# Larger share of edge-row loads on the SP and ACT queues, rows split into 16 padded parts, and t stored in halves

A Trainium2 kernel in raw Bass, reviewed for correctness before it was run.

## The reference

~~~python
import numpy as np
import jax
import jax.numpy as jnp
def _softmax(x, axis=-1):
    return jax.nn.softmax(x, axis=axis)
def _gelu(x):
    return jax.nn.gelu(x, approximate=True)
def _silu(x):
    return jax.nn.silu(x)
def _sigmoid(x):
    return jax.nn.sigmoid(x)
def _layernorm(x, axis=-1, eps=1e-05):
    m = jnp.mean(x, axis=axis, keepdims=True)
    v = jnp.var(x, axis=axis, keepdims=True)
    return (x - m) / jnp.sqrt(v + eps)
def _scatter_add(tgt, idx, src, axis=0):
    return tgt.at[idx].add(src)
def _segment_sum(src, seg, n):
    return jax.ops.segment_sum(src, seg, n)
kernel_name = 'mk_gnn_preln_d1_gnn_r8_3d1fe4'
def setup_inputs(seed: int=0):
    np.random.seed(seed)
    _w = jnp.asarray
    def _rec_inputs():
        import jax
        import jax.numpy as jnp
        _gk = jax.random.key(seed)
        x = -0.0002117 + 1 * jax.random.normal(jax.random.fold_in(_gk, 1), (12500, 256), jnp.float32)
        src = jax.random.randint(jax.random.fold_in(_gk, 2), (200000,), 0, 12500, jnp.int32)
        dst = jax.random.randint(jax.random.fold_in(_gk, 3), (200000,), 0, 12500, jnp.int32)
        _o = jnp.argsort(dst, stable=True)
        src = src[_o]
        dst = dst[_o]
        return (x, src, dst)
    x, src, dst = _rec_inputs()
    def _L0_gnn_setup():
        import jax, jax.numpy as jnp
        import numpy as np
        N = 12500
        D = 256
        E = 37500
        BN_EPS = 1e-05
        def _batchnorm(x, gamma, beta):
            mean = jnp.mean(x, axis=0)
            var = jnp.var(x, axis=0)
            return (x - mean) * jax.lax.rsqrt(var + BN_EPS) * gamma + beta
        key = jax.random.key(seed)
        ks = jax.random.split(key, 8)
        h = jax.random.normal(ks[0], (N, D), dtype=jnp.float32)
        edge_index = jax.random.randint(ks[1], (2, E), 0, N, dtype=jnp.int64)
        W1 = jax.random.normal(ks[2], (D, 2 * D), dtype=jnp.float32) / np.sqrt(D)
        b1 = jnp.zeros((2 * D,), dtype=jnp.float32)
        g1 = jnp.ones((2 * D,), dtype=jnp.float32)
        bt1 = jnp.zeros((2 * D,), dtype=jnp.float32)
        W2 = jax.random.normal(ks[3], (2 * D, D), dtype=jnp.float32) / np.sqrt(2 * D)
        b2 = jnp.zeros((D,), dtype=jnp.float32)
        g2 = jnp.ones((D,), dtype=jnp.float32)
        bt2 = jnp.zeros((D,), dtype=jnp.float32)
        eps_gin = jnp.zeros((), dtype=jnp.float32)
        return {'h': h, 'edge_index': edge_index, 'W1': W1, 'b1': b1, 'g1': g1, 'bt1': bt1, 'W2': W2, 'b2': b2, 'g2': g2, 'bt2': bt2, 'eps_gin': eps_gin}
    _L0_gnn_all = _L0_gnn_setup()
    _L0_gnn_in = {k: v for k, v in _L0_gnn_all.items() if k in ('W1', 'b1', 'g1', 'bt1', 'W2', 'b2', 'g2', 'bt2', 'eps_gin')}
    del _L0_gnn_all
    return {'x': x, 'src': src, 'dst': dst, 'L0_gnn_W1': _L0_gnn_in['W1'], 'L0_gnn_b1': _L0_gnn_in['b1'], 'L0_gnn_g1': _L0_gnn_in['g1'], 'L0_gnn_bt1': _L0_gnn_in['bt1'], 'L0_gnn_W2': _L0_gnn_in['W2'], 'L0_gnn_b2': _L0_gnn_in['b2'], 'L0_gnn_g2': _L0_gnn_in['g2'], 'L0_gnn_bt2': _L0_gnn_in['bt2'], 'L0_gnn_eps_gin': _L0_gnn_in['eps_gin']}
def reference(x, src, dst, L0_gnn_W1, L0_gnn_b1, L0_gnn_g1, L0_gnn_bt1, L0_gnn_W2, L0_gnn_b2, L0_gnn_g2, L0_gnn_bt2, L0_gnn_eps_gin):
    import jax
    import jax.numpy as jnp
    def _L0_gnn_ref(h, edge_index, W1, b1, g1, bt1, W2, b2, g2, bt2, eps_gin):
        import jax, jax.numpy as jnp
        import numpy as np
        N = 12500
        D = 256
        E = 37500
        BN_EPS = 1e-05
        def _batchnorm(x, gamma, beta):
            mean = jnp.mean(x, axis=0)
            var = jnp.var(x, axis=0)
            return (x - mean) * jax.lax.rsqrt(var + BN_EPS) * gamma + beta
        src, dst = (edge_index[0], edge_index[1])
        agg = jax.ops.segment_sum(h[src], dst, num_segments=N)
        z = (1.0 + eps_gin) * h + agg
        t = jnp.dot(z, W1) + b1
        t = jax.nn.relu(_batchnorm(t, g1, bt1))
        conv_out = jnp.dot(t, W2) + b2
        out = jax.nn.relu(_batchnorm(conv_out + h, g2, bt2))
        return out
    edge_index = jnp.stack([src, dst])
    h = jnp.maximum(_layernorm(x, axis=-1), 0.0)
    x = x + _L0_gnn_ref(h, edge_index, L0_gnn_W1, L0_gnn_b1, L0_gnn_g1, L0_gnn_bt1, L0_gnn_W2, L0_gnn_b2, L0_gnn_g2, L0_gnn_bt2, L0_gnn_eps_gin)
    return x
_drawn_inputs = setup_inputs
def setup_inputs(seed=0):
    import zlib
    import numpy as np
    out = dict(_drawn_inputs(seed))
    spreads = {'L0_gnn_b1': (0.0, 0.8),
     'L0_gnn_g1': (1.0, 0.2),
     'L0_gnn_bt1': (0.0, 0.302),
     'L0_gnn_b2': (0.0, 0.8),
     'L0_gnn_g2': (1.0, 0.2),
     'L0_gnn_bt2': (0.0, 0.1)}
    factors = {}
    for name, (base, spread) in spreads.items():
        noise = np.random.default_rng([zlib.crc32(name.encode()), seed]).standard_normal(out[name].shape)
        drawn = base * np.exp(spread * noise) if base else spread * noise
        out[name] = jnp.asarray(drawn.astype(out[name].dtype))
    for name, factor in factors.items():
        out[name] = (out[name] * factor).astype(out[name].dtype)
    return out
~~~

## The kernel before

This version passed the check below.

Parts that the change does not touch are left out, as marked.

~~~python
import concourse.bass as bass
from concourse import mybir
from contextlib import ExitStack
P = 128
D = 256
F = 512
DB, FB = D // P, F // P
GT = 8
PG = 2
SLOTS = GT * PG
RG = 4
W = 96
HALF = (W - 1) / 2
LN_EPS = BN_EPS = 1e-5
BANK = 512
Q = 4
QN = Q * P
TB = 3
XU = 8
XW = Q * D
X_FIRST = 4
X_EARLY = 16
SP_EIGHTHS = 12
ACT_EIGHTHS = 7
H_FROM = 30
H_NODES = 14
HB = 4
COPIES_FROM = H_FROM + 3
BASES = 8
LAST = 4
HALF_G = GT // 2
ROW_BUFS = 3
PIECE = 16
AT_ONCE = 32
QUAD = 4
ROW_BYTES = 4 * D
def ceil(a, b):
    return -(-a // b)
def build(nc, x, src, dst, W1, b1, g1, bt1, W2, b2, g2, bt2, eps_gin, out):
    f32, i32 = mybir.dt.float32, mybir.dt.int32
    ALU = mybir.AluOpType
    ACT = mybir.ActivationFunctionType
    X = mybir.AxisListType.X
    N, E = x.shape[0], src.shape[0]
    NI = ceil(E, P * SLOTS)
    NT = ceil(N, P)
    assert NI == NT and NI >= 4 and N % 4 == 0 and NI * PG <= BANK
    LASTN = N - P * (NT - 1)
    NG, NE = NI * PG, NI * SLOTS
    TILES = ceil(E, P)
    assert ceil(TILES, GT) == NG
    EB = ceil(NE, P)
    FULLB = E // (P * P)
    RROWS = E // P - FULLB * P
    REDGE = E % P
    NZ = NT * P + W
    GW = max(w for w in range(1, BANK + 1) if N % w == 0)
    NW = N // GW
    NQF, NQ = N // QN, ceil(N, QN)
    TAILN = N - NQF * QN
    assert NT % Q == 2 and TAILN == P + LASTN
    ctx = ExitStack()
    with ctx:
        def sb(name, shape, dt=f32):
            return ctx.enter_context(nc.sbuf_tensor(name, shape, dt))
        def sem(name):
            return ctx.enter_context(nc.semaphore(name))
        at_dram = nc.dram_tensor("row_at", (EB, P, P), i32, kind="Internal").ap()
        x_bytes = x.rearrange("n d -> (n d)").bitcast(mybir.dt.uint8)
        h_dram = nc.dram_tensor("h_rows", (N, D), f32, kind="Internal").ap()
        h_bytes = h_dram.rearrange("n d -> (n d)").bitcast(mybir.dt.uint8)
        H_ACT = H_FROM - 1
        def eighths(q, n):
            return q * n // 8
        per_tile = P // PIECE
        sp_groups = []
        while True:
            done = ceil(8 * per_tile * (len(sp_groups) + 1), SP_EIGHTHS)
# ... lines 79 to 81 left out
        SP_X = len(sp_groups)
# ... lines 83 to 93 left out
        t_dram = nc.dram_tensor("t_T", (NQ, P, FB, QN), f32, kind="Internal").ap()
# ... lines 95 to 97 left out
        WORK = 7 * XW
        ONCE = [n_early, n_w1, n_sel, n_tb, n_zt, D]
        MAIN = [WORK, sum(ONCE), 2 * EB * P + NE, 3 * GT * D]
        AHEAD2 = NQF - 1
        U_AT = X_EARLY * XW
        X_AFTER_T = (WORK + sum(ONCE[:3])) // XW
        TIN_AT = sum(MAIN[:3]) + GT * D
# ... lines 105 to 139 left out
        first_i = early_[0:SLOTS, 0:P].bitcast(i32)
        first_f = early_[0:SLOTS, P:2 * P]
        row0 = early_[:, 2 * P:3 * P]
        base_f = early_[:, 384:384 + NG]
        sched = early_[:, 384 + NG:384 + 2 * NG].bitcast(i32)
        iota_w = sb("iota_w", [P, W])
        ident = sb("ident", [P, P])
        prm = early_[0:18, 384 + 2 * NG:384 + 2 * NG + P]
        prmT = sb("prmT", [P, 18])
        b1T, g1T, bt1T = prmT[:, 0:4], prmT[:, 4:8], prmT[:, 8:12]
# ... lines 150 to 152 left out
        flag_f = sb("flag_f", [1, 1])
        flag = sb("flag", [1, 1], i32)
        st = sb("st", [P, 2, GT, 6])
        mv = sb("mv", [P, 2, GT, 2])
# ... lines 157 to 165 left out
        zt = [a.rearrange("p (f n) -> p f n", n=QN) for a in (piece[4], tables[:, EB * P:EB * P + n_zt])]
        tb = piece[3].rearrange("p (f n) -> p f n", n=QN)
        tb_last = tables[:, 0:FB * TAILN].rearrange("p (f n) -> p f n", n=TAILN)
        win_sb = [a[0:W, :] for a in after_rows[0:2]]
        W1s = piece[1].rearrange("p (k n) -> p k n", n=F)
        assert COPIES_FROM % 2 == 1 and COPIES_FROM > max(H_ACT, 2 * H_NODES + 2, NQ + 2)
        W2s = sb("W2s", [P, FB, D])
        st1 = piece[0][:, 0:FB * NQ * 6].rearrange("p (f s) -> p f s", f=FB)
        x_tail = aggT[:, :, 0:QN]
        rl = [W2s.rearrange("p f d -> p (f d)").rearrange("p (f n) -> p f n", n=QN),
              sb("rl_odd", [P, DB, QN])]
        last1 = sb("last1", [P, FB, 15])
        last2 = sb("last2", [P, DB, 3 + 6 * (NQ - AHEAD2)])
        rl_odd = rl[1].rearrange("p f n -> p (f n)")
        sp_rows = [rl_odd[:, b * D:(b + 1) * D] for b in range(ROW_BUFS)]
        sp_at = [rl_odd[0:1, ROW_BUFS * D + b * P:ROW_BUFS * D + (b + 1) * P].bitcast(i32) for b in (0, 1)]
        w2_early = W2s.rearrange("p f d -> p (f d)")
        act_rows = [w2_early[:, b * D:(b + 1) * D] for b in range(ROW_BUFS)]
        act_at = [w2_early[0:1, ROW_BUFS * D + b * P:ROW_BUFS * D + (b + 1) * P].bitcast(i32) for b in (0, 1)]
        mv1 = sb("mv1", [P, FB, 2])
        sc1 = sb("sc1", [P, FB])
        sh1 = sb("sh1", [P, FB])
        tmp1 = sb("tmp1", [P, FB])
        mv2 = sb("mv2", [P, DB, 2])
        sc2 = sb("sc2", [P, DB])
        sh2 = sb("sh2", [P, DB])
        tmp2 = sb("tmp2", [P, DB])
        ps = ctx.enter_context(nc.psum_tensor("ps", [P, 8, BANK], f32))
        win_ps = [ps[0:W, b, 0:D] for b in (0, 1)]
        winT_ps = ps[:, 2, 0:DB * W].rearrange("p (f w) -> p f w", w=W)
        hT_ps, hT_last = (a.rearrange("p (f n) -> p f n", n=P) for a in (ps[:, 3, 0:D], ps[:, 7, P:P + D]))
# ... lines 197 to 212 left out
        s_tabf, s_tr, s_trc = ([sem(f"{a}_{b}") for b in ("src", "dst")] for a in ("s_tabf", "s_tr", "s_trc"))
        s_base, s_pre, s_flagT, s_flag = sem("s_base"), sem("s_pre"), sem("s_flagT"), sem("s_flag")
        s_gd, s_gi, s_gr, s_gs, s_gh, s_gm, s_gp, s_gv, s_gq, s_gend = (
            sem(n) for n in ("s_gd", "s_gi", "s_gr", "s_gs", "s_gh", "s_gm", "s_gp", "s_gv", "s_gq", "s_gend"))
        s_idx0, s_idx = sem("s_idx0"), sem("s_idx")
        s_rows = [sem(f"s_rows{r}") for r in range(RG)]
        s_half = [[sem(f"s_half{g}_{h}") for h in (0, 1)] for g in range(LAST)]
        s_sprows = [sem(f"s_sprows{b}") for b in range(ROW_BUFS)]
        s_actrows = [sem(f"s_actrows{b}") for b in range(ROW_BUFS)]
        s_actat = [sem(f"s_actat{b}") for b in (0, 1)]
        s_spat = [sem(f"s_spat{b}") for b in (0, 1)]
# ... lines 224 to 231 left out
        s_ev, s_wT = sem("s_ev"), sem("s_wT")
        s_xbn, s_xmv, s_xsd, s_xrs, s_xst, s_hx, s_hT, s_hTc, s_zt, s_t, s_tb, s_tst, s_td = (
            sem(n) for n in ("s_xbn", "s_xmv", "s_xsd", "s_xrs", "s_xst", "s_hx", "s_hT", "s_hTc", "s_zt",
                             "s_t", "s_tb", "s_tst", "s_td"))
        s_td_full, s_td_tail = sem("s_td_full"), sem("s_td_tail")
        s_part1, s_part2 = sem("s_part1"), sem("s_part2")
        s_bn1, s_bn2, s_root1, s_root2 = sem("s_bn1"), sem("s_bn2"), sem("s_root1"), sem("s_root2")
# ... lines 239 to 243 left out
        NTR = ceil(EB, 4)
        ZW = D
        ZV = 20 * ZW
        ZA = [ZV, ZV + NZ // 4, ZV + NZ * 5 // 12, NZ]
        def wait_apart(eng, s, value):
            eng.wait_ge(s, value)
            eng.sem_inc(s_apart, 1)
        def sp_tile(g, k):
            return g in sp_groups and k == GT - 1
        def act_tile(g, k):
            return g in act_groups and k == GT - 2
        def half_rows(g, k):
            return s_half[g - NG + LAST][k // HALF_G]
        def pool_tiles(g):
            return sum(not sp_tile(g, k) and not act_tile(g, k) for k in range(tiles_of(g)))
        def slot(g):
            return 4 if g % RG == 1 and g >= H_FROM else g % RG
        def rows_of(g, k):
            if sp_tile(g, k):
                return sp_rows[sp_groups.index(g) % ROW_BUFS]
            if act_tile(g, k):
                return act_rows[act_groups.index(g) % ROW_BUFS]
            return rows[slot(g)][:, k, :]
        def row_pieces(first, end, tiles):
            return [divmod(n, P // PIECE) for n in range(first, min(end, tiles * P // PIECE))]
        def batch_rows(b):
            return P if b < NQF else TAILN // 4
        def batch_parts(b):
            return row_parts(batch_rows(b))
        def batch_count(b):
            return 16 * sum(len(batch_parts(j)) for j in range(b % HB, b + 1, HB))
        def batch_nodes(a, b, first, end):
            return a[b * QN + 4 * first:b * QN + 4 * end, :].rearrange("(p j) d -> p j d", j=4)
        NQUAD = (NT - H_NODES) // QUAD
        def quad_count(k):
            return 16 * (k // 2 + 1 + (k == NQUAD - 1))
        def quad_tile(c):
            k, j = divmod(c - H_NODES, QUAD)
            return quads[k % 2][:, j, :]
        def wait_h(eng):
            for b in range(NQ - HB, NQ):
                wait_apart(eng, s_hd[b % HB], batch_count(b))
        def wait_rows(eng, g):
            eng.wait_ge(s_rows[g % RG], 16 * sum(pool_tiles(j) for j in range(g % RG, g + 1, RG)))
            if g in sp_groups:
                j = sp_groups.index(g)
                eng.wait_ge(s_sprows[j % ROW_BUFS], 16 * P * (j // ROW_BUFS + 1))
            if g in act_groups:
                j = act_groups.index(g)
                eng.wait_ge(s_actrows[j % ROW_BUFS], 16 * P * (j // ROW_BUFS + 1))
        def tiles_of(g):
            return min(GT, TILES - g * GT)
        TAB_LOADS = 16 * (bool(FULLB) + bool(RROWS) + bool(REDGE))
        def at_least(i, least):
            return not isinstance(i, int) or i >= least
        def over(eng, first, n, body):
            for i in range(min(first, n)):
# ... lines 301 to 327 left out
        def _(sp):
# ... lines 329 to 335 left out
            for n, a in ((1, dst), (0, src)):
                at = FULLB * P * P
                if RROWS:
                    sp.dma_start(tab_i[n][0:RROWS, FULLB, :], a[at:at + RROWS * P].rearrange("(p e) -> p e", e=P)
                                 ).then_inc(s_tab[n], 16)
                if REDGE:
                    at += RROWS * P
                    sp.dma_start(tab_i[n][RROWS:RROWS + 1, FULLB, 0:REDGE], a[at:E].rearrange("(p e) -> p e", p=1)
                                 ).then_inc(s_tab[n], 16)
            r = 0
# ... lines 346 to 353 left out
            def load_node_tile(c, n=P):
                if c == 1:
                    sp.wait_ge(s_add, 1)
                if c >= 2:
                    sp.wait_ge(s_hx, c - 1)
                sp.dma_start(xt[c % 2][0:n, :], x[bass.ds(c * P, n), :]).then_inc(s_xt[c % 2], 16)
            def load_quad(k):
                if k >= 2:
                    sp.wait_ge(s_hT, H_NODES + QUAD * (k - 1))
                first = H_NODES + QUAD * k
                n = QUAD if k < NQUAD - 1 else QUAD - 1
                sp.dma_start(quads[k % 2][:, 0:n, :],
                             h_dram[first * P:(first + n) * P, :].rearrange("(j p) d -> p j d", p=P)
                             ).then_inc(s_quad[k % 2], 16)
                if n < QUAD:
                    sp.dma_start(quad_tile(NT - 1)[0:LASTN, :], h_dram[N - LASTN:N, :]).then_inc(s_quad[k % 2], 16)
            def store_t(q):
                sp.wait_ge(s_tb, FB * (q + 1))
                if q < NQF:
                    sp.dma_start(t_dram[q, :, :, :], tb[:, :, :]).then_inc(s_td if q < NQF - 1 else s_td_full, 16)
                else:
                    sp.dma_start(t_dram[q, :, :, 0:TAILN], tb_last[:, :, :]).then_inc(s_td_tail, 16)
            def load_x(i):
                k, r = i % XU, i // XU
                if r:
                    sp.wait_ge(s_x[k], x_loaded(i - XU))
                q, n = last_order(i)
                for a, b in row_parts(n):
                    sp.dma_start(x_place(i)[a:b, :, :],
                                 x[q * QN + 4 * a:q * QN + 4 * b, :].rearrange("(p b k) d -> p b (k d)", b=2, k=2)
                                 ).then_inc(s_x[k], 16)
            def load_at(j):
                b, p = divmod(sp_groups[j] * GT + GT - 1, P)
                sp.dma_start(sp_at[j % 2], at_dram[b, p:p + 1, :]).then_inc(s_spat[j % 2], 16)
            row_regs = []
            def load_rows(j, m):
                if m == 0:
                    if j + 1 < len(sp_groups):
                        load_at(j + 1)
                    if j >= ROW_BUFS:
                        sp.wait_ge(s_agg, sp_groups[j - ROW_BUFS] + 1)
                    sp.wait_ge(s_spat[j % 2], 16 * (j // 2 + 1))
                if m * PIECE % AT_ONCE == 0:
                    regs = [sp.alloc_register(f"row{j}_{m}_{k}") for k in range(AT_ONCE)]
                    sp.reg_load(regs, sp_at[j % 2][0:1, m * PIECE:m * PIECE + AT_ONCE])
                    row_regs.extend(regs)
                for k in range(PIECE):
                    e = m * PIECE + k
                    reg = row_regs.pop(0)
                    at = sp.snap(reg, donate=True, min_val=0, max_val=(N - 1) * ROW_BYTES)
                    a = x_bytes if j < SP_X else h_bytes
                    sp.dma_start(sp_rows[j % ROW_BUFS][e:e + 1, :].bitcast(mybir.dt.uint8),
                                 a[bass.ds(at, ROW_BYTES)].rearrange("(p e) -> p e", p=1)
                                 ).then_inc(s_sprows[j % ROW_BUFS], 16)
                    sp.free_register(reg)
            sp.wait_ge(s_at, 1)
            sp.dma_start(at_dram.rearrange("b p e -> p b e"), tab_i[0]).then_inc(s_atd, 16)
            def pieces_of_pass(c):
                if c < H_NODES:
                    return row_pieces(eighths(SP_EIGHTHS, c), eighths(SP_EIGHTHS, c + 1), SP_X)
                c -= H_NODES
                return [(SP_X + j, m) for j, m in row_pieces(eighths(SP_EIGHTHS, c), eighths(SP_EIGHTHS, c + 1),
                                                            len(sp_groups) - SP_X)]
            def load_t(q, k, r, n=QN):
                if at_least(q, 2):
                    sp.wait_ge(s_u, FB * (q - 1))
                sp.dma_start(tin[:, k % 2, :, 0:n],
                             t_dram[bass.ds(q, 1), :, :, 0:n].rearrange("c p f n -> p (c f) n")
                             ).then_inc(s_tin[k % 2], 16)
            T_AHEAD = 2
            for c in range(NT):
                if c == NT - 1:
                    store_t(NQF - 2)
                if c < H_NODES:
                    load_node_tile(c)
                elif c == H_NODES:
                    wait_h(sp)
                    load_quad(0)
                    load_quad(1)
                elif (c - H_NODES) % QUAD == 2 and (c - H_NODES) // QUAD + 2 < NQUAD + 1:
                    k = (c - H_NODES) // QUAD + 1
                    if k >= 2:
                        load_quad(k)
                if 2 * Q < c < NT - 1 and c % Q == 1:
                    q = (c - 2 * Q - 1) // Q
                    if q == NQF - 3:
                        sp.wait_ge(s_td, 16 * q)
                        load_t(0, 0, 0)
                    store_t(q)
                if c == 0:
                    sp.wait_ge(s_trc[0], NTR)
                    sp.wait_ge(s_trc[1], NTR)
                    for b in (2, 3):
                        sp.dma_start(hb[b], batch_nodes(x, b, 0, P)).then_inc(s_pl[b], 16)
                    sp.wait_ge(s_atd, 16)
                    load_at(0)
                for j, m in pieces_of_pass(c):
                    load_rows(j, m)
            sp.wait_ge(s_agg, act_groups[-1] + 1)
            sp.dma_start(W2s[:, :, :], W2.rearrange("(k p) n -> p k n", p=P)).then_inc(s_w, 16)
            sp.wait_ge(s_add, NG)
            sp.wait_ge(s_hT, NT)
            load_t(1, 1, 0)
            store_t(NQF - 1)
            for q in range(X_FIRST):
                load_x(q)
            store_t(NQF)
            sp.wait_ge(s_td, 16 * (NQF - 1))
            sp.wait_ge(s_bn1, 1)
            for q in range(NQF):
                if q == NQF - 1:
                    sp.wait_ge(s_td_full, 16)
                if q >= T_AHEAD:
                    load_t(q, q, 0)
                if X_FIRST + q == X_AFTER_T:
                    sp.wait_ge(s_td_full, 16)
                    sp.wait_ge(s_td_tail, 16)
                if X_FIRST + q < min(X_EARLY, NQF):
                    load_x(X_FIRST + q)
            sp.wait_ge(s_td_tail, 16)
            load_t(NQF, NQF, 0, TAILN)
            last = [NQ - 1 - (NQ - 1 - b) % 2 for b in (0, 1)]
            at_u = U_AT // XW
            in_1, in_0 = ceil(TIN_AT + FB * QN, XW), (U_AT + 2 * FB * QN) // XW
# ... lines 478 to 484 left out
            sp.wait_ge(s_rl, 2 * DB)
            load_x(NQ - 1)
            def store_out(i):
                sp.wait_ge(s_sum, i + 1)
                q, n = last_order(i)
                for a, b in row_parts(n):
                    sp.dma_start(out[q * QN + 4 * a:q * QN + 4 * b, :].rearrange("(p b k) d -> p b (k d)", b=2, k=2),
                                 x_place(i)[a:b, :, :]).then_inc(s_o, 16)
            for i in range(NQ - 1):
                store_out(i)
            q, n = last_order(NQ - 1)
            for b in (0, 1):
                sp.wait_ge(s_sum, NQ + b)
                sp.dma_start(out[q * QN:q * QN + 4 * n, :].rearrange("(p b k) d -> p b (k d)", b=2, k=2)[:, b, :],
                             x_place(NQ - 1)[:, b, :]).then_inc(s_o, 16)
            sp.wait_ge(s_o, 16 * (2 + sum(len(row_parts(last_order(i)[1])) for i in range(NQ - 1))))
        @block.gpsimd
        def _(pool):
# ... lines 503 to 512 left out
            def gather(g):
# ... lines 514 to 521 left out
                for k in range(tiles_of(g)):
# ... lines 523 to 530 left out
                    nc.gpsimd.indirect_dma_start(
                        out=rows[slot(g)][:, k, :], out_offset=None, in_=(x if g < H_FROM else h_dram)[:, :],
                        in_offset=bass.IndirectOffsetOnAxis(ap=at, axis=0)
                        ).then_inc(s_rows[g % RG] if g < NG - LAST else half_rows(g, k), 16)
            for g in range(RG):
                gather(g)
            pool.wait_ge(s_flag, 1)
            ok = pool.value_load(flag[0:1, 0:1], min_val=0, max_val=1)
            with pool.If(ok < 1):
                nc.gpsimd.iota(g_iota, pattern=[[1, GW]], base=0, channel_multiplier=0,
                               allow_small_or_imprecise_dtypes=True).then_inc(s_iota, 1)
                with pool.Fori(0, TILES) as t:
                    wait_apart(pool, s_gi, t + 1)
                    nc.gpsimd.indirect_dma_start(
                        out=g_row, out_offset=None, in_=x[:, :],
                        in_offset=bass.IndirectOffsetOnAxis(ap=g_idx, axis=0)).then_inc(s_gr, 16)
            for g in range(RG, NG):
                gather(g)
        @block.vector
        def _(dve):
            V = nc.vector
            def partial_moments(rows_of, stats, s_stats):
                for r, o in zip(rows_of, stats):
                    last = V.bn_stats(o, r)
# ... lines 555 to 635 left out
            own(V.tensor_reduce(flag_f[:, :], flag_ps, X, ALU.min))
            V.tensor_scalar(flag[:, :], flag_f[:, :], HALF, None, ALU.is_ge).then_inc(s_flag, 1)
            V.tensor_copy(prmT[:, :], prm_ps).then_inc(s_par, 1)
            V.tensor_scalar(eps1[:, :], eps1[:, :], 1.0, None, ALU.add).then_inc(s_par, 1)
            dve.wait_ge(s_par, done[0] + 2)
            V.tensor_copy(base_i[:, :], misc_ps[0:1, 0:NG]).then_inc(s_pre, 1)
            dve.wait_ge(s_flag, 1)
            ok = dve.value_load(flag[0:1, 0:1], min_val=0, max_val=1)
            dve.wait_ge(s_zero, 4)
            dve.wait_ge(s_pre, 2)
            with dve.If(ok < 1):
                dve.wait_ge(s_iota, 3)
                V.memset(g_nb, 0.0).then_inc(s_gd, 1)
                with dve.Fori(0, TILES) as t:
                    own = t * (4 + 2 * NW) + 1
                    dve.wait_ge(s_gd, own)
                    V.tensor_copy(g_idx, src_i[:, bass.ds(t, 1)]).then_inc(s_gi, 1)
                    V.tensor_copy(g_dst, dst_f[:, bass.ds(t, 1)]).then_inc(s_gd, 1)
                    dve.wait_ge(s_gr, 16 * t + 16)
                    V.bn_stats(g_stat, g_row).then_inc(s_gd, 1)
# ... lines 656 to 663 left out
                    with dve.Fori(0, NW) as w:
# ... lines 665 to 671 left out
                        V.tensor_tensor(z, z, g_ps[:, :, 0:GW], ALU.add).then_inc(s_gd, 1)
                V.memset(base_i[:, :], NT * P).then_inc(s_gend, 1)
                dve.wait_ge(s_gend, 1)
                dve.wait_ge(s_gd, TILES * (4 + 2 * NW) + 1)
# ... lines 676 to 706 left out
            def z_tile(c):
# ... lines 708 to 712 left out
                hT = hT_ps if c < NT - 1 else hT_last
                V.scalar_tensor_tensor(zt[q % 2][:, :, at:at + n], hT[:, :, 0:n], eps1[:, 0:1],
                                       aggT[:, :, c * P:c * P + n], ALU.mult, ALU.add).then_inc(s_zt, 1)
            def t_stats(q, m):
                dve.wait_ge(s_tb, FB * q + m + 1)
                t = tb if q < NQF else tb_last
                at = 3 + 6 * (q - NQF + 1)
                o = st1[:, m, q * 6:q * 6 + 6] if q < NQF - 1 else last1[:, m, at:at + 6]
                V.bn_stats(o, t[:, m, :]).then_inc(s_tst, 1)
            def statistics_batch(b):
# ... lines 723 to 740 left out
                V.tensor_scalar(last_[:, :, 2], last_[:, :, 2], float(chunks_ * QN), None, ALU.mult).then_inc(s_part, 1)
            def h_step(g):
                q, m = divmod(g - 2 * PG * Q, PG * Q)
                if m < FB:
                    t_stats(q, m)
                add_window(g - 4)
                dve.wait_ge(s_agg, g - 1)
                V.tensor_copy(win_sb[g % 2], win_ps[g % 2]).then_inc(s_ev, 1)
                q, m = divmod(g - 2 * PG * Q + 1, PG * Q)
                if m < FB:
                    dve.wait_ge(s_t, FB * q + m + 1)
                    if m == 0:
                        dve.wait_ge(s_td, 16 * q)
                    V.tensor_scalar(tb[:, m, :], t_ps[(FB * q + m) % TB][:, 0:QN], b1T[:, m:m + 1], None, ALU.add
                                    ).then_inc(s_tb, 1)
                dve.wait_ge(s_add, g - 3)
                V.tensor_tensor(sel[:, g % 2, :, :],
                                rel[:, g * GT:(g + 1) * GT].unsqueeze(2).to_broadcast([P, GT, W]),
                                iota_ps.unsqueeze(1).to_broadcast([P, GT, W]), ALU.is_equal).then_inc(s_sel, 1)
                if g % 2 == 1:
                    c = (g - 7) // 2
                    z, at = aggT[:, :, c * P:(c + 1) * P], c % Q * P
                    dve.wait_ge(s_hT, c + 1)
                    V.scalar_tensor_tensor(zt[c // Q % 2][:, :, at:at + P], hT_ps, eps1[:, 0:1], z, ALU.mult, ALU.add
                                           ).then_inc(s_zt, 1)
                    dve.wait_ge(s_zt, c + 1)
                    V.tensor_copy(z, hT_ps).then_inc(s_hTc, 1)
            def step(g):
                if 2 <= g < H_FROM:
                    statistics(g)
                if g % 2 == 0 and 0 <= (g - 4) // 2 < H_NODES:
                    statistics_node_tile((g - 4) // 2)
                if 2 <= g <= H_FROM:
                    inverse(g - 1)
                if g % 2 == 1 and 0 <= (g - 5) // 2 < H_NODES:
                    inverse_node_tile((g - 5) // 2)
                if 0 <= g - 2 < NQ:
                    inverse_batch(g - 2)
                if g < H_FROM:
                    mean_and_var(g)
                if g % 2 == 0 and 0 <= (g - 4) // 2 < H_NODES:
                    mean_and_var_node_tile((g - 4) // 2)
                if 2 <= g <= H_FROM:
                    shift(g - 1)
                if g % 2 == 1 and 0 <= (g - 5) // 2 < H_NODES:
                    shift_node_tile((g - 5) // 2)
                if 0 <= g - 2 < NQ:
                    shift_batch(g - 2)
                q, m = divmod(g - 2 * PG * Q, PG * Q)
                if q >= 0 and m < FB:
                    t_stats(q, m)
                if g >= 4:
# ... lines 793 to 886 left out
        def _(act):
            S = nc.scalar
# ... lines 889 to 894 left out
            act.wait_ge(s_tabf[0], 1)
            S.activation(tab_i[0], tab_f[0], ACT.Copy, scale=float(ROW_BYTES)).then_inc(s_at, 1)
            zero_step(1)
            for b in range(NTR):
# ... lines 899 to 947 left out
            def keep_hT(c):
                n = rows_of_node_tile(c)
                act.wait_ge(s_zt, c + 1)
                hT = hT_ps if c < NT - 1 else hT_last
                S.copy(aggT[:, :, c * P:c * P + n], hT[:, :, 0:n]).then_inc(s_hTc, 1)
            def keep_window(w):
                act.wait_ge(s_agg, w + 1)
                if w >= 2:
                    act.wait_ge(s_wT, w - 1)
                S.copy(win_sb[w % 2], win_ps[w % 2]).then_inc(s_ev, 1)
            def t_and_b1(q, m):
                act.wait_ge(s_t, FB * q + m + 1)
                if 1 <= q < NQF:
                    if m == 0:
                        act.wait_ge(s_td, 16 * q)
                    act.wait_ge(s_tst, FB * (q - 1) + m + 1)
                t, n = (tb, QN) if q < NQF else (tb_last, TAILN)
                S.activation(t[:, m, :], t_ps[(FB * q + m) % TB][:, 0:n], ACT.Identity, bias=b1T[:, m:m + 1], scale=1.0
                             ).then_inc(s_tb, 1)
            root(0)
            zero_step(2)
            normalise(0)
            act.wait_ge(s_flag, 1)
            ok = act.value_load(flag[0:1, 0:1], min_val=0, max_val=1)
            with act.If(ok < 1):
                with act.Fori(0, TILES) as t:
                    act.wait_ge(s_gv, t + 1)
# ... lines 975 to 978 left out
            def load_at(j):
                b, p = divmod(act_groups[j] * GT + GT - 2, P)
                act.dma_start(act_at[j % 2], at_dram[b, p:p + 1, :]).then_inc(s_actat[j % 2], 16)
            row_regs = []
            def load_rows(j, m):
                if m == 0:
                    if j + 1 < len(act_groups):
                        load_at(j + 1)
                    if j >= ROW_BUFS:
                        act.wait_ge(s_agg, act_groups[j - ROW_BUFS] + 1)
                    act.wait_ge(s_actat[j % 2], 16 * (j // 2 + 1))
                if m * PIECE % AT_ONCE == 0:
                    regs = [act.alloc_register(f"act_row{j}_{m}_{k}") for k in range(AT_ONCE)]
                    act.reg_load(regs, act_at[j % 2][0:1, m * PIECE:m * PIECE + AT_ONCE])
                    row_regs.extend(regs)
                for k in range(PIECE):
                    e = m * PIECE + k
                    reg = row_regs.pop(0)
                    at = act.snap(reg, donate=True, min_val=0, max_val=(N - 1) * ROW_BYTES)
                    act.dma_start(act_rows[j % ROW_BUFS][e:e + 1, :].bitcast(mybir.dt.uint8),
                                  h_bytes[bass.ds(at, ROW_BYTES)].rearrange("(p e) -> p e", p=1)
                                  ).then_inc(s_actrows[j % ROW_BUFS], 16)
                    act.free_register(reg)
            act.wait_ge(s_atd, 16)
            load_at(0)
            def step(g):
                if 0 <= g - 3 < NQ:
                    store_batch(g - 3)
                if HB <= g < NQ:
                    load_batch(g)
                if 2 <= g <= H_FROM:
                    normalise(g - 1)
                if g < H_FROM:
                    root(g)
                if g == H_ACT:
                    wait_h(act)
                if g >= H_ACT:
                    for j, m in row_pieces(eighths(ACT_EIGHTHS, g - H_ACT), eighths(ACT_EIGHTHS, g - H_ACT + 1),
                                           len(act_groups)):
                        load_rows(j, m)
                if g % 2 == 0 and g >= 4:
                    if (g - 4) // 2 < H_NODES:
                        root_node_tile((g - 4) // 2)
                    if 8 <= g < COPIES_FROM:
                        keep_hT((g - 8) // 2)
                if 2 <= g < COPIES_FROM:
                    keep_window(g - 2)
                if g % 2 == 1 and 0 <= (g - 5) // 2 < H_NODES:
                    norm_node_tile((g - 5) // 2)
                q, m = divmod(g - 2 * PG * Q + 1, PG * Q)
                if q >= 0 and m < FB and g < COPIES_FROM:
                    t_and_b1(q, m)
                if 0 <= g - 2 < NQ:
                    norm_batch(g - 2)
                if g - 1 < NQ:
                    root_batch(g - 1)
            for g in range(1, NG - 4):
                step(g)
            a, c, q = NG - 4, NT - 4, NQF - 2
            act.wait_ge(s_ev, a - 2)
            act.wait_ge(s_hTc, c - 1)
            act.wait_ge(s_tb, FB * q + 1)
            keep_window(a - 2)
            t_and_b1(q, 1)
# ... lines 1043 to 1073 left out
            def relu2(i):
# ... lines 1075 to 1077 left out
                for f in range(DB):
                    S.activation(rl[i % 2][:, f, 0:4 * n], aggT[:, f, q * QN:q * QN + 4 * n], ACT.Relu,
                                 bias=sh2[:, f:f + 1], scale=sc2[:, f:f + 1]).then_inc(s_rl, 1)
            for i in range(NQ):
                relu2(i)
        @block.tensor
        def _(pe):
            T = nc.tensor
# ... lines 1086 to 1103 left out
            def aggregate(g):
                if g >= 2:
                    pe.wait_ge(s_ev, g - 1)
                pe.wait_ge(s_sel, g + 1)
                if g < H_FROM:
                    pe.wait_ge(s_h, g + 1)
                elif g < NG - LAST:
                    wait_rows(pe, g)
                n = tiles_of(g)
                for k in range(n):
                    if g >= NG - LAST and k % HALF_G == 0:
                        pe.wait_ge(half_rows(g, k), 16 * min(HALF_G, n - k))
                    last = T.matmul(win_ps[g % 2], sel[:, g % 2, k, :], rows_of(g, k),
                                    start=k == 0, stop=k == n - 1)
                last.then_inc(s_agg, 1)
            def transpose_window(w):
                pe.wait_ge(s_ev, w + 1)
                if w >= 1:
                    pe.wait_ge(s_add, w)
                for f in range(DB):
                    last = T.transpose(winT_ps[:, f, :], win_sb[w % 2][:, f * P:(f + 1) * P], ident[0:W, 0:W])
                last.then_inc(s_wT, 1)
            def transpose_h(c):
                n = P if c < NT - 1 else LASTN
                if c < H_NODES:
                    pe.wait_ge(s_hx, c + 1)
                else:
                    k = (c - H_NODES) // QUAD
                    pe.wait_ge(s_quad[k % 2], quad_count(k))
                h = hx if c < H_NODES else quad_tile(c)
                if 1 <= c < NT - 1:
                    pe.wait_ge(s_hTc, c)
                if c == NT - 1:
                    pe.wait_ge(s_sel, NG)
                hT = hT_ps if c < NT - 1 else hT_last
                for f in range(DB):
                    last = T.transpose(hT[:, f, 0:n], h[0:n, f * P:(f + 1) * P], ident[0:n, 0:n])
                last.then_inc(s_hT, 1)
            def times_W1(q, m, first=0, end=Q):
                pe.wait_ge(s_zt, min(Q * q + end, NT))
                if FB * q + m >= TB:
                    pe.wait_ge(s_tb, FB * q + m - TB + 1)
                a, b = first * P, min(end * P, QN if q < NQF else TAILN)
                for k in range(DB):
                    last = T.matmul(t_ps[(FB * q + m) % TB][:, a:b], W1s[:, k, m * P:(m + 1) * P], zt[q % 2][:, k, a:b],
# ... lines 1149 to 1154 left out
            T.transpose(flag_ps, chk[:, 3:4], ident[:, :]).then_inc(s_flagT, 1)
            pe.wait_ge(s_flag, 1)
            ok = pe.value_load(flag[0:1, 0:1], min_val=0, max_val=1)
            with pe.If(ok < 1):
# ... lines 1159 to 1204 left out
            idle = 4 + FB * NQF % TB
            pe.wait_ge(s_tb, FB * NQF - TB + 1)
            keep_warm(4, idle)
            aggregate(a + 3)
# ... lines 1209 to 1240 left out
_INS = ["x", "src", "dst", "L0_gnn_W1", "L0_gnn_b1", "L0_gnn_g1", "L0_gnn_bt1", "L0_gnn_W2", "L0_gnn_b2",
        "L0_gnn_g2", "L0_gnn_bt2", "L0_gnn_eps_gin"]
def kernel(**inputs):
# ... lines 1244 to 1248 left out
    for name in _INS:
# ... lines 1250 to 1253 left out
        args.append(nc.dram_tensor(f"in_{name}", a.shape, mybir.dt.from_np(a.dtype), kind="ExternalInput").ap())
    out = nc.dram_tensor("out", inputs["x"].shape, mybir.dt.float32, kind="ExternalOutput").ap()
# ... lines 1256 to 1259 left out
~~~

## The change

The SP and ACT queues fetch more of the edge rows themselves, at 22 eighths of a piece per pass on SP and 11 eighths per step on ACT, to relieve the Pool gathers. Each row read from `h_dram` lands as 16 runs of 64 bytes at a pitch of 68 bytes, so one row DMA can spread over 16 DMA engines. The aggregation matmul reads that layout through a three-dimensional pattern. Index rows move to free columns to make room for the padding. Each t block up to block 22 is stored as two halves, so the first half leaves as soon as two of its four slices are ready.

~~~diff
--- before.py
+++ after.py
@@ -19,22 +19,26 @@
 XU = 8
 XW = Q * D
 X_FIRST = 4
 X_EARLY = 16
-SP_EIGHTHS = 12
-ACT_EIGHTHS = 7
+SP_EIGHTHS = 22
+ACT_EIGHTHS = 11
 H_FROM = 30
 H_NODES = 14
 HB = 4
 COPIES_FROM = H_FROM + 3
 BASES = 8
 LAST = 4
 HALF_G = GT // 2
+HALF_T = FB // 2
 ROW_BUFS = 3
 PIECE = 16
 AT_ONCE = 32
 QUAD = 4
 ROW_BYTES = 4 * D
+ROW_PARTS = 16
+PART_PITCH = 17
+ROW_PITCH = ROW_PARTS * PART_PITCH
 def ceil(a, b):
     return -(-a // b)
 def build(nc, x, src, dst, W1, b1, g1, bt1, W2, b2, g2, bt2, eps_gin, out):
     f32, i32 = mybir.dt.float32, mybir.dt.int32
@@ -176,13 +180,16 @@
               sb("rl_odd", [P, DB, QN])]
         last1 = sb("last1", [P, FB, 15])
         last2 = sb("last2", [P, DB, 3 + 6 * (NQ - AHEAD2)])
         rl_odd = rl[1].rearrange("p f n -> p (f n)")
-        sp_rows = [rl_odd[:, b * D:(b + 1) * D] for b in range(ROW_BUFS)]
-        sp_at = [rl_odd[0:1, ROW_BUFS * D + b * P:ROW_BUFS * D + (b + 1) * P].bitcast(i32) for b in (0, 1)]
+        sp_bufs = [rl_odd[:, b * ROW_PITCH:(b + 1) * ROW_PITCH] for b in range(ROW_BUFS)]
+        sp_at = [early_[0:1, n:n + P].bitcast(i32) for n in (FB * NQ * 6, FB * NQ * 6 + P)]
+        assert FB * NQ * 6 + 2 * P <= n_early
         w2_early = W2s.rearrange("p f d -> p (f d)")
-        act_rows = [w2_early[:, b * D:(b + 1) * D] for b in range(ROW_BUFS)]
-        act_at = [w2_early[0:1, ROW_BUFS * D + b * P:ROW_BUFS * D + (b + 1) * P].bitcast(i32) for b in (0, 1)]
+        act_bufs = [w2_early[:, b * ROW_PITCH:(b + 1) * ROW_PITCH] for b in range(ROW_BUFS)]
+        act_at = [w2_early[0:1, ROW_BUFS * ROW_PITCH:ROW_BUFS * ROW_PITCH + P].bitcast(i32),
+                  rl_odd[0:1, ROW_BUFS * ROW_PITCH:ROW_BUFS * ROW_PITCH + P].bitcast(i32)]
+        assert ROW_BUFS * ROW_PITCH + P <= FB * D
         mv1 = sb("mv1", [P, FB, 2])
         sc1 = sb("sc1", [P, FB])
         sh1 = sb("sh1", [P, FB])
         tmp1 = sb("tmp1", [P, FB])
@@ -257,13 +264,16 @@
         def pool_tiles(g):
             return sum(not sp_tile(g, k) and not act_tile(g, k) for k in range(tiles_of(g)))
         def slot(g):
             return 4 if g % RG == 1 and g >= H_FROM else g % RG
+        def in_parts(buf):
+            return buf.rearrange("p (b e) -> p b e", e=PART_PITCH)[:, :, 0:D // ROW_PARTS]
         def rows_of(g, k):
             if sp_tile(g, k):
-                return sp_rows[sp_groups.index(g) % ROW_BUFS]
+                buf = sp_bufs[sp_groups.index(g) % ROW_BUFS]
+                return buf[:, 0:D] if g < H_FROM else in_parts(buf)
             if act_tile(g, k):
-                return act_rows[act_groups.index(g) % ROW_BUFS]
+                return in_parts(act_bufs[act_groups.index(g) % ROW_BUFS])
             return rows[slot(g)][:, k, :]
         def row_pieces(first, end, tiles):
             return [divmod(n, P // PIECE) for n in range(first, min(end, tiles * P // PIECE))]
         def batch_rows(b):
@@ -366,12 +376,16 @@
                              h_dram[first * P:(first + n) * P, :].rearrange("(j p) d -> p j d", p=P)
                              ).then_inc(s_quad[k % 2], 16)
                 if n < QUAD:
                     sp.dma_start(quad_tile(NT - 1)[0:LASTN, :], h_dram[N - LASTN:N, :]).then_inc(s_quad[k % 2], 16)
+            def store_half_t(q, half):
+                a, b = half * HALF_T, (half + 1) * HALF_T
+                sp.wait_ge(s_tb, FB * q + b)
+                sp.dma_start(t_dram[q, :, a:b, :], tb[:, a:b, :]).then_inc(s_td, 16)
             def store_t(q):
                 sp.wait_ge(s_tb, FB * (q + 1))
                 if q < NQF:
-                    sp.dma_start(t_dram[q, :, :, :], tb[:, :, :]).then_inc(s_td if q < NQF - 1 else s_td_full, 16)
+                    sp.dma_start(t_dram[q, :, :, :], tb[:, :, :]).then_inc(s_td_full, 16)
                 else:
                     sp.dma_start(t_dram[q, :, :, 0:TAILN], tb_last[:, :, :]).then_inc(s_td_tail, 16)
             def load_x(i):
                 k, r = i % XU, i // XU
@@ -400,12 +414,16 @@
                 for k in range(PIECE):
                     e = m * PIECE + k
                     reg = row_regs.pop(0)
                     at = sp.snap(reg, donate=True, min_val=0, max_val=(N - 1) * ROW_BYTES)
-                    a = x_bytes if j < SP_X else h_bytes
-                    sp.dma_start(sp_rows[j % ROW_BUFS][e:e + 1, :].bitcast(mybir.dt.uint8),
-                                 a[bass.ds(at, ROW_BYTES)].rearrange("(p e) -> p e", p=1)
-                                 ).then_inc(s_sprows[j % ROW_BUFS], 16)
+                    buf = sp_bufs[j % ROW_BUFS].bitcast(mybir.dt.uint8)[e:e + 1, :]
+                    if j < SP_X:
+                        sp.dma_start(buf[:, 0:ROW_BYTES], x_bytes[bass.ds(at, ROW_BYTES)].rearrange("(p e) -> p e", p=1)
+                                     ).then_inc(s_sprows[j % ROW_BUFS], 16)
+                    else:
+                        sp.dma_start(buf.rearrange("p (b e) -> p b e", b=ROW_PARTS)[:, :, 0:ROW_BYTES // ROW_PARTS],
+                                     h_bytes[bass.ds(at, ROW_BYTES)].rearrange("(p b e) -> p b e", p=1, b=ROW_PARTS)
+                                     ).then_inc(s_sprows[j % ROW_BUFS], 16)
                     sp.free_register(reg)
             sp.wait_ge(s_at, 1)
             sp.dma_start(at_dram.rearrange("b p e -> p b e"), tab_i[0]).then_inc(s_atd, 16)
             def pieces_of_pass(c):
@@ -422,9 +440,10 @@
                              ).then_inc(s_tin[k % 2], 16)
             T_AHEAD = 2
             for c in range(NT):
                 if c == NT - 1:
-                    store_t(NQF - 2)
+                    for half in (0, 1):
+                        store_half_t(NQF - 2, half)
                 if c < H_NODES:
                     load_node_tile(c)
                 elif c == H_NODES:
                     wait_h(sp)
@@ -433,20 +452,22 @@
                 elif (c - H_NODES) % QUAD == 2 and (c - H_NODES) // QUAD + 2 < NQUAD + 1:
                     k = (c - H_NODES) // QUAD + 1
                     if k >= 2:
                         load_quad(k)
-                if 2 * Q < c < NT - 1 and c % Q == 1:
-                    q = (c - 2 * Q - 1) // Q
-                    if q == NQF - 3:
-                        sp.wait_ge(s_td, 16 * q)
+                if 2 * Q <= c < NT - 1 and c % Q <= 1:
+                    q, half = divmod(c - 2 * Q, Q)
+                    if q == NQF - 3 and half == 0:
+                        sp.wait_ge(s_td, 32 * q)
                         load_t(0, 0, 0)
-                    store_t(q)
+                    if q <= NQF - 3:
+                        store_half_t(q, half)
                 if c == 0:
                     sp.wait_ge(s_trc[0], NTR)
                     sp.wait_ge(s_trc[1], NTR)
                     for b in (2, 3):
                         sp.dma_start(hb[b], batch_nodes(x, b, 0, P)).then_inc(s_pl[b], 16)
                     sp.wait_ge(s_atd, 16)
+                    sp.wait_ge(s_flag, 1)
                     load_at(0)
                 for j, m in pieces_of_pass(c):
                     load_rows(j, m)
             sp.wait_ge(s_agg, act_groups[-1] + 1)
@@ -457,9 +478,9 @@
             store_t(NQF - 1)
             for q in range(X_FIRST):
                 load_x(q)
             store_t(NQF)
-            sp.wait_ge(s_td, 16 * (NQF - 1))
+            sp.wait_ge(s_td, 32 * (NQF - 1))
             sp.wait_ge(s_bn1, 1)
             for q in range(NQF):
                 if q == NQF - 1:
                     sp.wait_ge(s_td_full, 16)
@@ -749,9 +770,9 @@
                 q, m = divmod(g - 2 * PG * Q + 1, PG * Q)
                 if m < FB:
                     dve.wait_ge(s_t, FB * q + m + 1)
                     if m == 0:
-                        dve.wait_ge(s_td, 16 * q)
+                        dve.wait_ge(s_td, 32 * q)
                     V.tensor_scalar(tb[:, m, :], t_ps[(FB * q + m) % TB][:, 0:QN], b1T[:, m:m + 1], None, ALU.add
                                     ).then_inc(s_tb, 1)
                 dve.wait_ge(s_add, g - 3)
                 V.tensor_tensor(sel[:, g % 2, :, :],
@@ -958,9 +979,9 @@
             def t_and_b1(q, m):
                 act.wait_ge(s_t, FB * q + m + 1)
                 if 1 <= q < NQF:
                     if m == 0:
-                        act.wait_ge(s_td, 16 * q)
+                        act.wait_ge(s_td, 32 * q)
                     act.wait_ge(s_tst, FB * (q - 1) + m + 1)
                 t, n = (tb, QN) if q < NQF else (tb_last, TAILN)
                 S.activation(t[:, m, :], t_ps[(FB * q + m) % TB][:, 0:n], ACT.Identity, bias=b1T[:, m:m + 1], scale=1.0
                              ).then_inc(s_tb, 1)
@@ -994,10 +1015,11 @@
                 for k in range(PIECE):
                     e = m * PIECE + k
                     reg = row_regs.pop(0)
                     at = act.snap(reg, donate=True, min_val=0, max_val=(N - 1) * ROW_BYTES)
-                    act.dma_start(act_rows[j % ROW_BUFS][e:e + 1, :].bitcast(mybir.dt.uint8),
-                                  h_bytes[bass.ds(at, ROW_BYTES)].rearrange("(p e) -> p e", p=1)
+                    buf = act_bufs[j % ROW_BUFS].bitcast(mybir.dt.uint8)[e:e + 1, :]
+                    act.dma_start(buf.rearrange("p (b e) -> p b e", b=ROW_PARTS)[:, :, 0:ROW_BYTES // ROW_PARTS],
+                                  h_bytes[bass.ds(at, ROW_BYTES)].rearrange("(p b e) -> p b e", p=1, b=ROW_PARTS)
                                   ).then_inc(s_actrows[j % ROW_BUFS], 16)
                     act.free_register(reg)
             act.wait_ge(s_atd, 16)
             load_at(0)
@@ -1112,10 +1134,12 @@
                 n = tiles_of(g)
                 for k in range(n):
                     if g >= NG - LAST and k % HALF_G == 0:
                         pe.wait_ge(half_rows(g, k), 16 * min(HALF_G, n - k))
-                    last = T.matmul(win_ps[g % 2], sel[:, g % 2, k, :], rows_of(g, k),
-                                    start=k == 0, stop=k == n - 1)
+                    win = win_ps[g % 2]
+                    if g >= H_FROM and (sp_tile(g, k) or act_tile(g, k)):
+                        win = win.rearrange("p (b e) -> p b e", b=ROW_PARTS)
+                    last = T.matmul(win, sel[:, g % 2, k, :], rows_of(g, k), start=k == 0, stop=k == n - 1)
                 last.then_inc(s_agg, 1)
             def transpose_window(w):
                 pe.wait_ge(s_ev, w + 1)
                 if w >= 1:
~~~

## The check

The check is the build for the chip, then a run in the instruction-level simulator with its race detector on. The run must end, and the outputs must be finite and agree with the reference within bounds. The ways it can end:

A. it passes
B. a data race: two accesses to the same memory (SBUF, PSUM or DRAM) that nothing orders, a PSUM bank conflict among them
C. a semaphore race: a wait that different increments can meet, or an increment or clear that is not ordered with a wait and can change what the wait sees
D. deadlock or hang: instructions wait on each other for ever, whether the build finds the cycle, the simulator stops, or the run times out
E. NaN or inf turns up in an output or on the way
F. wrong values: finite, but they differ from the reference by more than the check allows
G. a read of memory that was never written or still holds another tile's data, or an access out of bounds
H. the build refuses the kernel: no space, an operand or instruction that the hardware rules do not allow, or a check of the builder such as low-precision accumulation
I. the chip stops the program with an error

## The review, before the run

Sizes: N=12500, NT=98, NG=196, NQF=24, NQ=25, FB=4, DB=2.

**Index rows moved into `early_` (least trusted).** `sp_at` now covers columns 600:728 and 728:856 on partition 0.
- `st1` takes 0:600, so the two are disjoint.
- The new columns overlap `sched` (580:776) and `prm` (776:904). They are guarded by `sp.wait_ge(s_flag, 1)` before `load_at(0)`.
- DVE raises `s_flag` after the check, which is presumably what `sched` feeds. The `prmT` copy follows the flag with no visible wait on PE, so `prm` must already have been transposed before `s_flagT`. A late reader of `sched` in the omitted lines would be a race.
- The new wait should close no cycle. Pool's first four gathers, the tables and `hb` loads are issued before it, and node tile 1 waits for `s_add` anyway.
- Later x loads over this area follow SP's own register loads in queue order.

**Other buffers.** Three buffers of 272 columns end at 816. `act_at` takes 816:944 of `W2s` and of `rl_odd`, both 1024 wide, with no overlap. W2 is loaded after `s_agg` of the last ACT group. `relu2` overwrites `rl_odd` on ACT, after ACT's own register loads.

**Padded layout.** The DMA writes 16 runs of 64 bytes at pitch 68. `in_parts` reads 16 fp32 at pitch 17, which is the same bytes, so padding is never read. All later dimensions stay inside one partition's row. The output is viewed as [96,16,16] over the same 256 PSUM columns, so accumulation with unpadded tiles is unaffected. `start` falls on k=0, which is never an SP or ACT tile. The x-phase layout is contiguous on both sides: `j < SP_X` in the load and `g < H_FROM` in the read.

**Row ring.** One SP tile takes 64/22, about 2.9 passes.
- Four x tiles probably fit before pass 14, so x reuse of a buffer now occurs. Tile 3 starts at pass 9 and waits for `s_agg` of the first SP group.
- With three buffers, a reload at pass c waits for a group about 12 steps behind plus the fixed lead of the schedule. That group should need only node tiles and t stores issued earlier, unless the hidden lead exceeds roughly 16.
- From step 33 the ACT step loop holds essentially only row loads, so its ring cannot block itself.
- `s_sprows` reaches about 11·2048=22528. Each wait equals the total that can have been issued.
- The 32 registers are still consumed in order, two pieces per load.

**t halves.** For c=8..93 with c%4 in {0,1}, `divmod(c - 2 * Q, Q)` gives q=0..21 and half 0 or 1. c=96 gives q=22 and is skipped. c=97 stores both halves of q=22. The total is 23·32=736, matching `32 * (NQF - 1)`.
- At q=21, half 0, 42 DMAs have been issued: 672=`32 * q`.
- At m=0 of block q, the DVE and ACT waits equal everything issued so far, since the next half needs `s_tb` at 4q+2. The rule in the Trainium skill's "DMA: Bandwidth & Descriptors", that a shared semaphore shows completion only at the full count, is respected.
- Half 0 is read while slices 2 and 3 are written; these are disjoint. All four slices are rewritten only after both halves land.
- `load_t(0, 0, 0)` moves from pass 93 to pass 92. The required t store and the `load_quad(20)` wait still precede it. `TIN_AT` appears to be row slot 1, unused by gathers after `H_FROM`.

**Deadlock at the earlier store.** Pass 8+4q waits for slice 1 of block q, written at step 16+8q. That needs node tiles up to 4q+3, already loaded. SP tiles not yet loaded belong to groups from about 22+8q.

**Numerics.** Arithmetic is unchanged; only the transport of rows differs.

Remaining doubts: omitted code with an old count on `s_td`, the hidden group lead, and a late reader of `early_`.

A 0.78, B 0.07, C 0.02, D 0.05, E 0.01, F 0.02, G 0.01, H 0.03, I 0.01

Forecast: A

## The result

The version passed the check. It also gave the right result on a Trainium2 chip.

## Which parts matter

Each of these was run through the same check:

- the change without its part at lines 449 to 753 (from `load_at(0)`) of the kernel before: failed with a data race ("RaceCondition: Single-core race (core 0) / WRITE(arena) without proper synchronization with prior op WRITE(arena) which is Pool instruction #10, but this WRITE is only synchronized with Pool instructions through #9. The current op is SDMA packets on HWDGE queue of SP (qSPDynamicHW) engines 0 (#22 on engine 0). / Prior Instruction I-4606 :  PL Iota out=[dt.int32@arena_set+7748:[[25000, 128], [1, 196]]] pattern=[[128, 98], [0, 2]] base=-128 channel_multiplier=0  update:S[s_iota]++1")

## Why

**The index rows in `early_`.** The run with a part left out decides this place. That part starts at SP's first `load_at(0)` and ends in `h_step`. It holds the new `sp.wait_ge(s_flag, 1)` and two of the changed counts, `sp.wait_ge(s_td, 32 * (NQF - 1))` and DVE's `dve.wait_ge(s_td, 32 * q)`.

Without the part, the tool reports a Pool `Iota` write of 196 int32 columns at `arena_set+7748` against a write from SP's DMA queue. `WORK` is 7 * 1024 = 7168 and `sched` begins at column 384 + 196 = 580 of `early_`. If `early_` starts at `WORK`, 7168 + 580 = 7748, so the write is the fill of `sched`; its int32 type and width of 196 agree.

`sp_at[0]` covers columns 600:728, inside `sched` (580:776) on partition 0. SP's earlier waits, `s_trc` and `s_atd` among them, cover Pool only "through #9", while the iota is #10. `s_flag` closes the gap. DVE raises it late, after the `flag_ps` chain, and the passing run shows no unordered access to `sched` or `prm`. `sp_at[1]` (728:856) also overlaps `prm` (776:904), but its first load comes inside `load_rows`, after the same wait.

The old index rows lay in `rl_odd` and needed no such wait. Moving them made it necessary.

**The t halves.** Blocks 0 to 21 are stored in two halves by the passes with `c % Q <= 1`, and block 22 in two at the last pass. That is 46 increments of 16, or 736 = `32 * (NQF - 1)`. Block 23 still uses `s_td_full`.

Before block q is written over block q-1 in `tb`, DVE or ACT waits for `32 * q`, which is everything stored for blocks 0 to q-1. The next half cannot be issued yet, because it waits for `FB * q + 2` on `s_tb`. So the count is the full total and no later DMA can fill it. Had ACT's wait kept `16 * q`, its wait before block 2 would be 32. Block 0's two halves alone could meet that, and `tb` could be overwritten while block 1 is still being read. Not run: the left-out run restored the old counts on SP and DVE but not ACT's, and there the tool named the `sched` race.

The first half reads `tb[:, 0:2]` after slices 0 and 1 are counted. At the printed late handoff from DVE to ACT, `act.wait_ge(s_tb, FB * q + 1)` keeps the count in slice order.

**The padded rows.** Sixteen runs of 64 bytes at a pitch of 68 are sixteen runs of 16 floats at a pitch of 17. `in_parts` reads exactly those, so the padding is never an operand. Rows from `x` are written flat and read as `buf[:, 0:D]`. The write tests `j < SP_X` and the read tests `g < H_FROM`. If the two tests disagreed, a tile would be read in the wrong layout. Not run.

**The faster row schedule.** Each reload waits for `s_agg` of the group three tiles back, and the run ended. The evidence does not show how much margin remains before a larger rate would block SP, since the group lists are in lines left out.

## On a chip

The version also gave the right result on a Trainium2 chip, so nothing visible in the output is left open for those inputs. A right result does not by itself prove the ordering: the Trainium skill's page "DMA: Bandwidth & Descriptors" says that only a DMA's full semaphore count shows its data has landed. Here the printed waits on `s_td` match full totals, which rests on the code.

## The review in hindsight

The forecast was right. The deciding step was to set `sp_at` against the other users of `early_`: columns 600:728 and 728:856 against `sched` (580:776) and `prm` (776:904), "guarded by `sp.wait_ge(s_flag, 1)` before `load_at(0)`". The left-out run shows that this wait is needed; the other parts were not left out in a run of their own.

One thing was left unsaid. The review named a late reader of `sched` as the remaining hazard, which is a fair question once the wait is there. Without the wait, the access that the tool found unordered was the Pool write that fills `sched`, and the review did not ask whether `s_trc` and `s_atd` already covered that writer.

The count of half stores against `32 * q` and `32 * (NQF - 1)` was sound, and the argument that no later half can fill the wait closes it.

## What to carry to other kernels

When a buffer is moved onto space that another value used earlier, list every writer as well as every reader of the old value, on every engine, and find the wait that covers each one. Waits that were enough for the old place may stop one instruction short for the new one, as the left-out run shows. When one store becomes two on the same semaphore, recount every wait on it and check that no later increment can arrive before the wait is meant to pass.
